# Spreading the per-chunk state product, gating and norm work of the chunk loop across the output matmuls, and emitting the last input-projection evacuation after the first gate loads

A Trainium2 kernel in raw Bass for eight cores, reviewed for correctness before it was run.

## The reference

~~~python
import numpy as np
import jax
import jax.numpy as jnp
def _softmax(x, axis=-1):
    return jax.nn.softmax(x, axis=axis)
def _gelu(x):
    return jax.nn.gelu(x, approximate=True)
def _silu(x):
    return jax.nn.silu(x)
def _sigmoid(x):
    return jax.nn.sigmoid(x)
def _layernorm(x, axis=-1, eps=1e-5):
    m = jnp.mean(x, axis=axis, keepdims=True)
    v = jnp.var(x, axis=axis, keepdims=True)
    return (x - m) / jnp.sqrt(v + eps)
def _scatter_add(tgt, idx, src, axis=0):
    return tgt.at[idx].add(src)
def _segment_sum(src, seg, n):
    return jax.ops.segment_sum(src, seg, n)
kernel_name = 'mk_seq_postln_d1_jaxref_1024_cd08b8'
def setup_inputs(seed: int = 0):
    np.random.seed(seed)
    _w = jnp.asarray
    def _L0_attn_setup():
        import jax, jax.numpy as jnp
        import numpy as np
        D_MODEL = 1024
        EXPAND = 2
        D_INNER = D_MODEL * EXPAND
        C = 8
        B, T = (4, 2048)
        key = jax.random.key(seed)
        ks = jax.random.split(key, 8)
        x = jax.random.normal(ks[0], (B, T, D_MODEL), jnp.float32)
        a = np.log(1.0 / np.exp(np.log(0.999) / C) - 1.0)
        b = np.log(1.0 / np.exp(np.log(0.9) / C) - 1.0)
        omega = (a + (b - a) * jax.random.uniform(ks[1], (1, 1, D_INNER))).astype(jnp.float32)
        s = 0.02
        Win = (jax.random.normal(ks[2], (2 * D_INNER, D_MODEL)) * s).astype(jnp.float32)
        Wl = (jax.random.normal(ks[3], (D_INNER, D_INNER)) * s).astype(jnp.float32)
        bl = jnp.zeros((D_INNER,), jnp.float32)
        Wv = (jax.random.normal(ks[4], (D_INNER, D_INNER)) * s).astype(jnp.float32)
        bv = jnp.zeros((D_INNER,), jnp.float32)
        Wout = (jax.random.normal(ks[5], (D_MODEL, D_INNER)) * s).astype(jnp.float32)
        return dict(x=x, omega=omega, Win=Win, Wl=Wl, bl=bl, Wv=Wv, bv=bv, Wout=Wout)
    _L0_attn_in = _L0_attn_setup()
    def _L0_ffn_setup():
        import jax, jax.numpy as jnp
        import numpy as np
        B, S, D_IN, D_OUT = (16, 4096, 1024, 1024)
        ACT_BITS = 8
        QB = float(2 ** (ACT_BITS - 1) - 1)
        key = jax.random.key(seed)
        k1, k2, k3 = jax.random.split(key, 3)
        x = jax.random.normal(k1, (B, S, D_IN), dtype=jnp.float32)
        ternary_weight = jax.random.randint(k2, (D_OUT, D_IN), 0, 3, dtype=jnp.int32)
        bias = jax.random.normal(k3, (D_OUT,), dtype=jnp.float32)
        act_scale = (jnp.max(jnp.abs(x)) / QB).astype(jnp.float32)
        return {'x': x, 'ternary_weight': ternary_weight, 'bias': bias, 'act_scale': act_scale}
    _L0_ffn_in = _L0_ffn_setup()
    _d = {
        "L0_attn_x": _L0_attn_in["x"],
        "L0_attn_omega": _L0_attn_in["omega"],
        "L0_attn_Win": _L0_attn_in["Win"],
        "L0_attn_Wl": _L0_attn_in["Wl"],
        "L0_attn_bl": _L0_attn_in["bl"],
        "L0_attn_Wv": _L0_attn_in["Wv"],
        "L0_attn_bv": _L0_attn_in["bv"],
        "L0_attn_Wout": _L0_attn_in["Wout"],
        "L0_ffn_ternary_weight": _L0_ffn_in["ternary_weight"],
        "L0_ffn_bias": _L0_ffn_in["bias"],
        "L0_ffn_act_scale": _L0_ffn_in["act_scale"],
    }
    _x0 = _d["L0_attn_x"]
    _d["L0_attn_x"] = jax.random.normal(jax.random.fold_in(jax.random.key(seed), 1), (8, 2048, 1024), dtype=_x0.dtype)
    del _x0
    return _d
def reference(L0_attn_x, L0_attn_omega, L0_attn_Win, L0_attn_Wl, L0_attn_bl, L0_attn_Wv, L0_attn_bv, L0_attn_Wout, L0_ffn_ternary_weight, L0_ffn_bias, L0_ffn_act_scale):
    def _L0_attn_ref(x, omega, Win, Wl, bl, Wv, bv, Wout):
        import jax, jax.numpy as jnp
        import numpy as np
        D_MODEL = 1024
        EXPAND = 2
        D_INNER = D_MODEL * EXPAND
        C = 8
        B, T = (4, 2048)
        xz = jnp.einsum('btd,ed->bte', x, Win)
        xi, z = jnp.split(xz, 2, axis=-1)
        log_lam = -C * jax.nn.softplus(omega) * jax.nn.sigmoid(jnp.einsum('bti,ji->btj', xi, Wl) + bl)
        lam = jnp.exp(log_lam)
        v = jnp.einsum('bti,ji->btj', xi, Wv) + bv
        h0 = xi[:, 0]
        def step(h_prev, inp):
            x_t, v_t, lam_t = inp
            vh = jnp.sum(v_t * h_prev, axis=-1, keepdims=True)
            vv = jnp.sum(v_t * v_t, axis=-1, keepdims=True)
            Qh = h_prev - 2.0 * v_t * (vh / vv)
            h = lam_t * Qh + (1.0 - lam_t) * x_t
            return (h, h)
        xs = (jnp.swapaxes(xi[:, 1:], 0, 1), jnp.swapaxes(v[:, 1:], 0, 1), jnp.swapaxes(lam[:, 1:], 0, 1))
        _, hs = jax.lax.scan(step, h0, xs)
        h = jnp.concatenate([h0[:, None], jnp.swapaxes(hs, 0, 1)], axis=1)
        return jnp.einsum('bti,di->btd', jax.nn.silu(z) * h, Wout)
    def _L0_ffn_ref(x, ternary_weight, bias, act_scale):
        import jax, jax.numpy as jnp
        import numpy as np
        B, S, D_IN, D_OUT = (16, 4096, 1024, 1024)
        ACT_BITS = 8
        QB = float(2 ** (ACT_BITS - 1) - 1)
        scale = jnp.maximum(act_scale, 1e-05)
        x_int = jnp.clip(jnp.round(x / scale), -QB, QB)
        x_dq = jnp.nan_to_num(x_int * scale, nan=0.0, posinf=10000.0, neginf=-10000.0)
        w = ternary_weight.astype(jnp.float32) - 1.0
        return jnp.einsum('bsi,oi->bso', x_dq, w) + bias
    x = L0_attn_x
    x = _layernorm(x + _L0_attn_ref(x, L0_attn_omega, L0_attn_Win, L0_attn_Wl, L0_attn_bl, L0_attn_Wv, L0_attn_bv, L0_attn_Wout), axis=-1)
    x = _layernorm(x + _L0_ffn_ref(x, L0_ffn_ternary_weight, L0_ffn_bias, L0_ffn_act_scale), axis=-1)
    return x
~~~

## The kernel before

This version passed the check below.

~~~python
import numpy as np
import concourse.bass as bass
import concourse.mybir as mybir
from concourse.bass_utils import run_bass_kernel_spmd
F32 = mybir.dt.float32
F32R = mybir.dt.float32r
BF16 = mybir.dt.bfloat16
I32 = mybir.dt.int32
AL = mybir.AluOpType
AF = mybir.ActivationFunctionType
X = mybir.AxisListType.X
ENGS = ("tensor", "vector", "scalar", "gpsimd", "sync")
SEM = {"tensor": "pe", "vector": "dv", "scalar": "ac", "gpsimd": "po"}
D = 1024
N = 2048
T = 2048
L = 128
NIC = N // 128
NDC = D // 128
NCH = T // L
H = 1024
RND = 12582912.0
BASE = 16512
KB = 1024
class Queue:
    def __init__(self):
        self.ops = {e: [] for e in ENGS}
        self.count = {}
        self.seen = {e: {} for e in ENGS}
    def do(self, eng, fn, waits=(), inc=True, sem=None, by=1):
        need = []
        for t in waits:
            if t is None:
                continue
            s, v = t
            if self.seen[eng].get(s, 0) < v:
                need.append((s, v))
                self.seen[eng][s] = v
        tok = None
        s = sem or (SEM[eng] if inc else None)
        if s is not None:
            self.count[s] = self.count.get(s, 0) + by
            tok = (s, self.count[s])
        self.ops[eng].append((fn, tuple(need), s, by))
        return tok
def build():
    nc = bass.Bass("TRN2", target_bir_lowering=False)
    q = Queue()
    def dram(name, shape, dt, kind="Internal"):
        return nc.dram_tensor(name, shape, dt, kind=kind)
    d_xfm = dram("x_fm", [D, T], F32, "ExternalInput")
    d_xtm = dram("x_tm", [T, D], F32, "ExternalInput")
    d_win = dram("w_in", [2 * NIC, 128, D], F32, "ExternalInput")
    d_wl = dram("w_l", [NIC, 128, N], F32, "ExternalInput")
    d_wv = dram("w_v", [NIC, 128, N], F32, "ExternalInput")
    d_wo = dram("w_out", [NIC, 128, D], F32, "ExternalInput")
    d_wf = dram("w_ffn", [D, D], I32, "ExternalInput")
    d_cols = dram("cols", [128, 3 * NIC], F32, "ExternalInput")
    d_bf = dram("b_ffn", [128, D], F32, "ExternalInput")
    d_sc = dram("scal", [128, 1], F32, "ExternalInput")
    d_out = dram("out", [T, D], F32, "ExternalOutput")
    d_xi = dram("xis", [NIC, 128, 2, T], BF16)
    d_z = dram("zs", [NCH, 128, NIC, L], F32)
    d_k = dram("ks", [NCH, 128, NIC, L], F32)
    d_a = dram("as_", [NCH, 128, NIC, L], F32)
    d_w = dram("ws", [NCH, 128, NIC, L], F32)
    d_n = dram("ns", [NCH, 128, NIC, L], F32)
    d_s = dram("ss", [NCH, 128, NIC, L], F32)
    d_wos = dram("wos", [NIC, 128, 2 * D], BF16)
    d_wfs = dram("wfs", [NDC, 128, D], BF16)
    pat = np.zeros((128, H), np.float32)
    pat[:, ::L] = 1.0
    c_id = nc.inline_tensor(np.eye(128, dtype=np.float32), "c_ident")
    c_sl2 = nc.inline_tensor(np.tril(np.full((128, 128), -2.0, np.float32), -1), "c_sl2")
    c_pat = nc.inline_tensor(pat, "c_pat")
    def at(name, shape, dt, kb):
        return nc.alloc_sbuf_tensor_at(name, shape, dt, offset=BASE + int(kb * KB))
    QS = [at("QS%d" % h, [128, H], F32, 196 + 4 * h) for h in range(2)]
    L0 = at("L0", [128, NIC * NCH], F32, 204)
    IDE = at("IDE", [128, 128], F32, 205)
    IDB = at("IDB", [128, 128], BF16, 205.5)
    CSL2 = at("CSL2", [128, 128], F32, 205.75)
    COLS = at("COLS", [128, 3 * NIC], F32, 206.25)
    WOM2 = at("WOM2", [128, NIC], F32, 206.5)
    WOMN = at("WOMN", [128, NIC], F32, 206.5625)
    STATE = at("STATE", [128, NIC], F32, 206.625)
    ST1 = at("ST1", [128, NIC], F32, 206.6875)
    ONE = at("ONE", [128, 1], F32, 206.75)
    SCL = at("SCL", [128, 1], F32, 206.78125)
    RSC = at("RSC", [128, 1], F32, 206.8125)
    VVD = at("VVD", [128, 1], F32, 206.84375)
    DVN = at("DVN", [128, 1], F32, 206.875)
    DVP = at("DVP", [128, 1], F32, 206.90625)
    STT = [at("STT%d" % i, [128, 16], F32, 206.9375 + 0.0625 * i) for i in range(2)]
    BL = COLS[:, 0:NIC]
    BV = COLS[:, NIC:2 * NIC]
    WOM = COLS[:, 2 * NIC:3 * NIC]
    XH = [at("XH%d" % i, [128, T], F32R, 8 * i) for i in range(NDC)]
    XL = [at("XL%d" % i, [128, T], F32R, 64 + 8 * i) for i in range(NDC)]
    XRAW = [at("XRAW%d" % i, [128, T], F32, 128 + 8 * i) for i in range(2)]
    XMSK = at("XMSK", [128, T], I32, 144)
    WRAW = [at("WRAW%d" % i, [128, D], F32, 152 + 4 * i) for i in range(2)]
    WMSK = at("WMSK", [128, D], I32, 160)
    WH = [at("WH%d" % i, [128, D], F32R, 164 + 4 * i) for i in range(2)]
    WL = [at("WL%d" % i, [128, D], F32R, 172 + 4 * i) for i in range(2)]
    XOUT = [at("XOUT%d" % i, [128, 2 * T], BF16, 180 + 8 * i) for i in range(2)]
    ZOUT = [at("ZOUT%d" % i, [128, T], F32, 180 + 8 * i) for i in range(2)]
    ORAW = [at("ORAW%d" % i, [128, D], F32, 128 + 8 * i) for i in range(2)]
    OOUT = [at("OOUT%d" % i, [128, 2 * D], BF16, 132 + 8 * i) for i in range(2)]
    XI_KB = [144, 148]
    for j in range(4):
        XI_KB += [8 * j, 8 * j + 4, 64 + 8 * j, 68 + 8 * j]
    XI_KB = XI_KB[:NIC]
    XI = [at("XI%d" % i, [128, 2 * H], BF16, XI_KB[i]) for i in range(NIC)]
    GRAW = [at("GRAW0", [128, N], F32, 128), at("GRAW1", [128, N], F32, 32)]
    GB = [at("GB0", [128, 2 * N], BF16, 136), at("GB1", [128, 2 * N], BF16, 40),
          at("GB2", [128, 2 * N], BF16, 48)]
    G2KB = [[88 + 4 * i for i in range(7)],
            [116, 120, 124, 56, 60, 152, 156]]
    GT = [[at("G%s%d" % (n, p), [128, H], F32, G2KB[p][i])
           for i, n in enumerate(("LS", "GE", "RE", "NC", "PS", "V", "W"))]
          for p in range(2)]
    PAT = at("PAT", [128, H], F32, 160)
    WO = [at("WO%d" % i, [128, 2 * D], BF16, XI_KB[i]) for i in range(NIC)]
    WFF = at("WFF", [128, NDC * D], BF16, 40)
    K = at("K", [128, NIC * L], F32, 164)
    A = at("A", [128, NIC * L], F32, 172)
    W = at("W", [128, NIC * L], F32, 180)
    NCT = at("NCT", [128, NIC * L], F32, 188)
    LS = at("LS", [128, NIC * L], F32, 128)
    Z = at("Z", [128, NIC * L], F32, 32)
    GHL = [at("GHL%d" % i, [128, 2 * NIC * L], BF16, 88 + 8 * i) for i in range(2)]
    XTM = [at("XTM%d" % i, [128, D], F32, 104 + 4 * i) for i in range(2)]
    R1 = at("R1", [128, D], F32, 112)
    Y1 = [at("Y1%d" % i, [128, D], F32, 116 + 4 * i) for i in range(2)]
    BFN = at("BFN", [128, D], F32, 124)
    OUT = [at("OUT%d" % i, [128, D], F32, 56 + 4 * i) for i in range(2)]
    XNT = at("XNT", [128, D], BF16, 152)
    QB = at("QB", [128, D], BF16, 154)
    PP = [at("PP%d" % i, [128, 256], F32, 156 + i) for i in range(2)]
    XT = [at("XT%d" % i, [128, 128], F32, 158 + 0.5 * i) for i in range(2)]
    SCG = at("SCG", [128, 128], F32, 159)
    UB = at("UB", [128, 128], F32, 159.5)
    pb = [nc.alloc_psum_tensor("pb%d" % i, [128, 512], F32) for i in range(8)]
    free = [None] * 8
    def pe(out, lhsT, rhs, start, stop, waits=(), inc=False):
        return q.do("tensor", lambda e: e.matmul(out, lhsT, rhs, start=start, stop=stop),
                    waits, inc)
    def tr(out, src, ident, waits=(), inc=True):
        return q.do("tensor", lambda e: e.transpose(out, src, ident), waits, inc)
    def dve(fn, waits=()):
        return q.do("vector", fn, waits)
    def act(out, src, func, waits=(), bias=None, scale=None):
        kw = {}
        if bias is not None:
            kw["bias"] = bias
        if scale is not None:
            kw["scale"] = scale
        return q.do("scalar", lambda e: e.activation(out, src, func, **kw), waits)
    def dma(dst, src, sem, waits=(), eng="sync"):
        return q.do(eng, lambda e: e.dma_start(dst, src), waits, sem=sem, by=16)
    def tt(out, a, b, op, waits=()):
        return dve(lambda e: e.tensor_tensor(out, a, b, op), waits)
    t_split_free = [None, None]
    t_raw = [None] * NDC
    t_xh = [None] * NDC
    t_xl = [None] * NDC
    t_wraw = {}
    t_wh = {}
    t_wl = {}
    t_wmm = [None] * (2 * NIC)
    def load_x(dc):
        t_raw[dc] = dma(XRAW[dc % 2][:, :], d_xfm[dc * 128:(dc + 1) * 128, :], "lx%d" % (dc % 2),
                        (t_xl[dc - 2],) if dc > 1 else ())
    def split_x(dc):
        s = dc % 2
        prev = (t_xh[dc - 1], t_xl[dc - 1]) if dc else ()
        t_m = dve(lambda e: e.tensor_scalar(XMSK[:, :], XRAW[s].bitcast(I32)[:, :], -4096, None,
                                            AL.bitwise_and), (t_raw[dc],) + prev)
        msk = XMSK.bitcast(F32)[:, :]
        t_xh[dc] = act(XH[dc][:, :], msk, AF.Copy, (t_m,))
        t_xl[dc] = tt(XL[dc][:, :], XRAW[s][:, :], msk, AL.subtract, (t_m,))
    def load_w(ec):
        t_wraw[ec] = dma(WRAW[ec % 2][:, :], d_win[ec], "lw%d" % (ec % 2),
                         (t_wl[ec - 2],) if ec > 1 else (), eng="sync")
    def split_w(ec):
        s = ec % 2
        prev = (t_wh[ec - 1], t_wl[ec - 1]) if ec else ()
        done = t_wmm[ec - 2] if ec > 1 else None
        t_m = dve(lambda e: e.tensor_scalar(WMSK[:, :], WRAW[s].bitcast(I32)[:, :], -4096, None,
                                            AL.bitwise_and), (t_wraw[ec],) + prev)
        msk = WMSK.bitcast(F32)[:, :]
        t_wh[ec] = act(WH[s][:, :], msk, AF.Copy, (t_m, done))
        t_wl[ec] = tt(WL[s][:, :], WRAW[s][:, :], msk, AL.subtract, (t_m, done))
    def mm_in(ec, dc):
        s = ec % 2
        b0 = 4 * s
        first = tuple(free[b0:b0 + 4]) if dc == 0 else ()
        wh = WH[s][:, dc * 128:(dc + 1) * 128]
        wl = WL[s][:, dc * 128:(dc + 1) * 128]
        tok = None
        for i, (lhs, rhs, ws) in enumerate(((wh, XH, (t_wh[ec], t_xh[dc]) + first),
                                            (wh, XL, (t_xl[dc],)),
                                            (wl, XH, (t_wl[ec],)))):
            for qt in range(4):
                tok = pe(pb[b0 + qt][:, :], lhs, rhs[dc][:, qt * 512:(qt + 1) * 512],
                         dc == 0 and i == 0, dc == NDC - 1 and i == 2,
                         ws if qt == 0 else (), inc=(i == 2 and qt == 3))
        return tok
    t_xst = [None] * NIC
    t_zst = [None] * NIC
    t_out = [None, None]
    def evac_in(ec):
        s = ec % 2
        b0 = 4 * s
        tok = t_wmm[ec]
        w = []
        for qt in range(4):
            ps = pb[b0 + qt][:, :]
            c = slice(qt * 512, (qt + 1) * 512)
            if ec < NIC:
                hi = XOUT[s][:, c]
                lo = XOUT[s][:, T + qt * 512:T + (qt + 1) * 512]
                t_h = act(hi, ps, AF.Copy, (tok, t_out[s]))
                t = tt(lo, ps, hi, AL.subtract, (t_h, t_out[s]))
            else:
                t = act(ZOUT[s][:, c], ps, AF.Silu, (tok, t_out[s]))
            free[b0 + qt] = t
            w.append(t)
        if ec < NIC:
            t_out[s] = t_xst[ec] = dma(
                d_xi[ec], XOUT[s][:, :].rearrange("p (a t) -> p a t", a=2), "so%d" % s, w)
        else:
            t_out[s] = t_zst[ec - NIC] = dma(
                d_z[:, :, ec - NIC, :].rearrange("c p t -> p c t"),
                ZOUT[s][:, :].rearrange("p (c t) -> p c t", c=NCH), "so%d" % s, w)
    t_ocv = [None, None]
    t_ost = [None, None]
    def prep(job):
        s = job % 2
        if job < NIC:
            t_l = dma(ORAW[s][:, :], d_wo[job], "lo%d" % s, (t_ocv[s], t_xl[NDC - 1]))
            hi, lo = OOUT[s][:, 0:D], OOUT[s][:, D:2 * D]
            t_h = act(hi, ORAW[s][:, :], AF.Copy, (t_l, t_ost[s]))
            t_ocv[s] = tt(lo, ORAW[s][:, :], hi, AL.subtract, (t_h, t_ost[s]))
            t_ost[s] = dma(d_wos[job], OOUT[s][:, :], "sw%d" % s, (t_ocv[s],))
        else:
            k = job - NIC
            raw = ORAW[s].bitcast(I32)[:, :]
            t_l = dma(raw, d_wf[k * 128:(k + 1) * 128, :], "lo%d" % s, (t_ocv[s],))
            t_ocv[s] = dve(lambda e: e.tensor_scalar_add(OOUT[s][:, 0:D], raw, -1.0),
                           (t_l, t_ost[s]))
            t_ost[s] = dma(d_wfs[k], OOUT[s][:, 0:D], "sw%d" % s, (t_ocv[s],))
    load_x(0)
    load_w(0)
    load_w(1)
    load_x(1)
    dma(COLS[:, :], d_cols[:, :], "lc")
    dma(SCL[:, :], d_sc[:, :], "lc")
    dma(IDE[:, :], c_id[:, :], "lc")
    t_con = dma(CSL2[:, :], c_sl2[:, :], "lc")
    split_w(0)
    split_x(0)
    split_w(1)
    for dc in range(NDC):
        if dc:
            split_x(dc)
        if dc + 2 < NDC:
            load_x(dc + 2)
        for ec in range(2):
            t_wmm[ec] = mm_in(ec, dc)
        if dc == 3:
            load_w(2)
            load_w(3)
    t_e = act(WOM2[:, :], WOM, AF.Exp, (t_con,))
    t_e = act(WOM2[:, :], WOM2[:, :], AF.Ln, (t_e,), bias=1.0)
    t_e = dve(lambda e: e.tensor_scalar_mul(WOM2[:, :], WOM2[:, :], -8.0), (t_e,))
    t_wom = dve(lambda e: e.tensor_scalar_mul(WOMN[:, :], WOM2[:, :], -1.0), (t_e,))
    t_c = dve(lambda e: e.memset(ONE[:, :], 1.0))
    t_c = dve(lambda e: e.tensor_copy(IDB[:, :], IDE[:, :]), (t_con,))
    t_c = dve(lambda e: e.tensor_scalar_max(SCL[:, :], SCL[:, :], 1e-5), (t_con,))
    t_con2 = dve(lambda e: e.reciprocal(RSC[:, :], SCL[:, :]), (t_c,))
    split_w(2)
    evac_in(0)
    for ec in range(2, 2 * NIC):
        evac_in(ec - 1)
        if ec + 1 < 2 * NIC:
            split_w(ec + 1)
        if ec + 2 < 2 * NIC:
            load_w(ec + 2)
        t_dc = []
        for dc in range(NDC):
            t_wmm[ec] = mm_in(ec, dc)
            t_dc.append(t_wmm[ec])
        if ec - 4 < NIC + NDC and ec >= 4:
            prep(ec - 4)
    t_dcl = t_dc
    evac_in(2 * NIC - 1)
    t_in_pe = t_wmm[2 * NIC - 1]
    t_oall_cv = (t_ocv[0], t_ocv[1], t_ost[0], t_ost[1])
    t_xi = [[None] * NIC for _ in range(2)]
    t_ximm = [None] * NIC
    t_rec = [None] * NIC
    t_graw = {}
    t_gcv = {}
    t_ghi = {}
    t_gmm = {}
    t_gst = [[None] * 5 for _ in range(2)]
    t_gfree = [None, None]
    t_qs = [None, None]
    t_l0 = None
    t_gall = [[], []]
    TILES = [(h, jc, kind) for h in range(2) for jc in range(NIC) for kind in range(2)]
    def load_xi(h, ic):
        if h == 0:
            if ic < 2:
                ws = (t_xl[NDC - 1], t_xh[NDC - 1])
            else:
                ws = (t_dcl[(ic - 2) // 4],)
            ws += (t_xst[ic],)
        else:
            ws = (t_ximm[ic], t_rec[ic])
        t_xi[h][ic] = dma(XI[ic][:, :].rearrange("p (a t) -> p a t", a=2),
                          d_xi[ic][:, :, h * H:(h + 1) * H], "lxi%d" % ic, ws)
    def load_g(n):
        h, jc, kind = TILES[n]
        s = n % 2
        ws = (t_gcv[n - 2],) if n > 1 else (t_oall_cv if s == 0 else (t_dcl[4],))
        t_graw[n] = dma(GRAW[s][:, :], (d_wl, d_wv)[kind][jc], "lg%d" % s, ws)
    def split_g(n):
        s, b = n % 2, n % 3
        if n > 2:
            ws = (t_gmm[n - 3],)
        else:
            ws = (t_oall_cv, (t_dcl[5],), (t_dcl[6],))[n]
        hi, lo = GB[b][:, 0:N], GB[b][:, N:2 * N]
        t_ghi[n] = act(hi, GRAW[s][:, :], AF.Copy, (t_graw[n],) + ws)
        t_gcv[n] = tt(lo, GRAW[s][:, :], hi, AL.subtract, (t_ghi[n],) + ws)
    def mm_gate(n):
        h, jc, kind = TILES[n]
        b = n % 3
        bk = 2 * (n % 4)
        tok = None
        for ic in range(NIC):
            wh = GB[b][:, ic * 128:(ic + 1) * 128]
            wl = GB[b][:, N + ic * 128:N + (ic + 1) * 128]
            for i, (lhs, off, ws) in enumerate((
                    (wh, 0, (t_xi[h][ic],) + ((t_ghi[n], free[bk], free[bk + 1]) if ic == 0 else ())),
                    (wh, H, ()),
                    (wl, 0, (t_gcv[n],) if ic == 0 else ()))):
                for qt in range(2):
                    tok = pe(pb[bk + qt][:, :], lhs, XI[ic][:, off + qt * 512:off + (qt + 1) * 512],
                             ic == 0 and i == 0, ic == NIC - 1 and i == 2,
                             ws if qt == 0 else (), inc=(i == 2 and qt == 1))
            t_ximm[ic] = tok
        t_gmm[n] = tok
    def starts(buf):
        return buf[:, :].rearrange("p (c t) -> p c t", t=L)[:, :, 0]
    def forget(n):
        nonlocal t_l0
        h, jc, _ = TILES[n]
        bk = 2 * (n % 4)
        p = (n // 2) % 2
        gls, gge, gre, gnc, gps, gv, gw = GT[p]
        old = tuple(t_gst[p]) + (t_gfree[p],) + ((t_in_pe,) + tuple(t_out) if n < 4 else ())
        ts = []
        for qt in range(2):
            t = act(gps[:, qt * 512:(qt + 1) * 512], pb[bk + qt][:, :], AF.Sigmoid,
                    (t_gmm[n],) + old, bias=BL[:, jc:jc + 1])
            free[bk + qt] = t
            ts.append(t)
        sc, sn = WOM2[:, jc:jc + 1], WOMN[:, jc:jc + 1]
        t_ls = act(gls[:, :], gps[:, :], AF.Exp, (t, t_wom) + old, scale=sc)
        t_ge = act(gge[:, 1:H], gps[:, 0:H - 1], AF.Exp, (t,), scale=sc)
        t_re = act(gre[:, 1:H], gps[:, 0:H - 1], AF.Exp, (t,), scale=sn)
        hi, lo = XI[jc][:, 0:H], XI[jc][:, H:2 * H]
        t_x = t_rec[jc] = tt(gnc[:, :], hi, lo, AL.add, (t_xi[h][jc],) + old)
        if h == 0:
            t_ls = dve(lambda e: e.memset(gls[:, 0:1], 0.0), (t_ls,))
        t_n = dve(lambda e: e.scalar_tensor_tensor(gnc[:, :], gls[:, :], -1.0, gnc[:, :],
                                                   AL.add, AL.mult), (t_ls, t_x))
        l0 = L0[:, jc * NCH + 8 * h:jc * NCH + 8 * h + 8]
        t_l0 = dve(lambda e: e.tensor_copy(l0, starts(gls)), (t_ls,))
        t_z = dve(lambda e: e.memset(starts(gls), 0.0), (t_l0, t_n))
        t_g0 = dve(lambda e: e.memset(starts(gge), 0.0), (t_ge,))
        t_r0 = dve(lambda e: e.memset(starts(gre), 0.0), (t_re,))
        t_ge = dve(lambda e: e.tensor_tensor_scan(gge[:, :], gge[:, :], PAT[:, :], 0.0,
                                                  AL.mult, AL.add), (t_g0, t_pat))
        t_re = dve(lambda e: e.tensor_tensor_scan(gre[:, :], gre[:, :], PAT[:, :], 0.0,
                                                  AL.mult, AL.add), (t_r0,))
        t_p = dve(lambda e: e.tensor_tensor_scan(gps[:, 1:H], gls[:, 0:H - 1], gnc[:, 0:H - 1], 0.0,
                                                 AL.mult, AL.subtract), (t_z, t_n, t_re))
        t_p = dve(lambda e: e.memset(starts(gps), 0.0), (t_p,))
        return t_ge, t_re, t_p, t_z, t_n
    def values(n, toks):
        t_ge, t_re, t_p, t_z, t_n = toks
        h, jc, _ = TILES[n]
        bk = 2 * (n % 4)
        p = (n // 2) % 2
        gls, gge, gre, gnc, gps, gv, gw = GT[p]
        old = (t_gfree[p],)
        for qt in range(2):
            t = act(gv[:, qt * 512:(qt + 1) * 512], pb[bk + qt][:, :], AF.Identity,
                    (t_gmm[n],) + old, bias=BV[:, jc:jc + 1])
            free[bk + qt] = t
        cs = slice(8 * h, 8 * h + 8)
        def put(dst, buf, sem, tok):
            return dma(dst[cs, :, jc, :].rearrange("c p t -> p c t"),
                       buf[:, :].rearrange("p (c t) -> p c t", t=L), sem + str(p), (tok,))
        t_k = tt(gge[:, :], gv[:, :], gge[:, :], AL.mult, (t, t_ge))
        t_a = tt(gre[:, :], gv[:, :], gre[:, :], AL.mult, (t, t_re))
        t_w = tt(gw[:, :], gls[:, :], gv[:, :], AL.mult, (t, t_z, t_gst[p][2]))
        l0 = L0[:, jc * NCH + 8 * h:jc * NCH + 8 * h + 8]
        t_w = tt(starts(gw), l0, starts(gv), AL.mult, (t_w, t_l0))
        if jc == 0:
            t_qs[h] = tt(QS[h][:, :], gv[:, :], gps[:, :], AL.mult, (t, t_p))
            t_gfree[p] = t_qs[h]
        else:
            t_q = tt(gps[:, :], gv[:, :], gps[:, :], AL.mult, (t, t_p))
            t_gfree[p] = t_qs[h] = tt(QS[h][:, :], QS[h][:, :], gps[:, :], AL.add, (t_q, t_qs[h]))
        t_gst[p] = [put(d_k, gge, "sk", t_k), put(d_a, gre, "sa", t_a), put(d_w, gw, "sv", t_w),
                    put(d_n, gnc, "sn", t_n), put(d_s, gls, "sl", t_z)]
        if jc >= NIC - 2:
            t_gall[h] += t_gst[p]
    t_pat = dma(PAT[:, :], c_pat[:, :], "lp", (t_wh[2 * NIC - 1], t_wl[2 * NIC - 1]))
    load_g(0)
    for ic in range(NIC):
        load_xi(0, ic)
    load_g(1)
    split_g(0)
    split_g(1)
    load_g(2)
    toks = None
    NT = len(TILES)
    for n in range(NT):
        h, jc, kind = TILES[n]
        if n + 2 < NT:
            split_g(n + 2)
        if n + 3 < NT:
            load_g(n + 3)
        mm_gate(n)
        if n == NT // 2 - 1:
            for ic in range(NIC):
                load_xi(1, ic)
        if kind == 0:
            toks = forget(n)
        else:
            values(n, toks)
    t_g_pe = t_gmm[NT - 1]
    def v3(buf):
        return buf[:, :].rearrange("p (c t) -> p c t", t=L)
    t_ld = {}
    t_use = {}
    def load_c(name, buf, src, c, ws):
        t_ld[name, c] = dma(buf[:, :], src[c].rearrange("p i t -> p (i t)"), "c" + name, ws)
    h0 = tuple(t_gall[0])
    h1 = tuple(t_gall[1])
    t_last_st = tuple(t_gst[0]) + tuple(t_gst[1])
    load_c("K", K, d_k, 0, h0 + (t_in_pe, t_out[0], t_out[1]))
    load_c("A", A, d_a, 0, ())
    load_c("W", W, d_w, 0, ())
    load_c("N", NCT, d_n, 0, ())
    load_c("S", LS, d_s, 0, (t_gcv[NT - 2],))
    load_c("Z", Z, d_z, 0, (t_gcv[NT - 1],) + (t_zst[NIC - 1], t_zst[NIC - 2]))
    t_wo = [None] * NIC
    for ic in range(NIC):
        t_wo[ic] = dma(WO[ic][:, :], d_wos[ic], "lwo%d" % ic, (t_ximm[ic], t_rec[ic]) + t_oall_cv)
    t_wff = dma(WFF[:, :].rearrange("p (k n) -> p k n", k=NDC),
                d_wfs[:, :, :].rearrange("k p n -> p k n"), "lwf", (t_g_pe,))
    t_bfn = dma(BFN[:, :], d_bf[:, :], "lbf", t_last_st + (t_gfree[0], t_gfree[1]))
    t_xtm = {}
    def load_xtm(c):
        t_xtm[c] = dma(XTM[c % 2][:, :], d_xtm[c * L:(c + 1) * L, :], "lt%d" % (c % 2),
                       (t_use.get(("R1", c - 2)),))
    load_xtm(0)
    load_xtm(1)
    t_state = None
    t_xt = {}
    t_dvp = {}
    t_prev_ub = None
    t_gam = {}
    t_free5 = None
    t_free6 = None
    t_pp = {}
    def gram(c):
        nonlocal t_free5
        tok = None
        for ic in range(NIC):
            cs = slice(ic * L, (ic + 1) * L)
            tok = pe(pb[5][:, 0:128], K[:, cs], A[:, cs], ic == 0, ic == NIC - 1,
                     (t_ld["K", c], t_ld["A", c], t_free5, free[5], t_g_pe) if ic == 0 else (),
                     inc=ic == NIC - 1)
        t_use["A", c] = tok
        return tok
    chain = {}
    def chain_prep(c, t_gr):
        ps = pb[5][:, 0:128]
        old = t_last_st + (t_gfree[0], t_gfree[1]) if c == 0 else ()
        t = tt(SCG[:, :], ps, IDE[:, :], AL.mult, (t_gr,) + old)
        t = dve(lambda e: e.reduce_sum(VVD[:, :], SCG[:, :], X), (t,))
        t = dve(lambda e: e.reciprocal(DVN[:, :], VVD[:, :]), (t,))
        t_s = dve(lambda e: e.scalar_tensor_tensor(PP[0][:, 0:128], ps, DVN[:, :], CSL2[:, :],
                                                   AL.mult, AL.mult), (t, chain.get("xm")))
        t_dvp[c] = dve(lambda e: e.tensor_scalar_mul(DVP[:, :], DVN[:, :], 2.0),
                       (t_prev_ub,))
        chain.update(s=t_s, c=c, g=t_s)
    def chain_step(k):
        nonlocal t_free5, t_free6
        c = chain["c"]
        if k == 0:
            t = tr(pb[6][:, 128:256], PP[0][:, 0:128], IDE[:, :], (chain["s"], t_free6, free[6]))
            t_a = act(PP[0][:, 128:256], pb[6][:, 128:256], AF.Copy, (t, chain.get("sq")))
            t_x = tt(XT[1][:, :], pb[6][:, 128:256], IDE[:, :], AL.add, (t_a, t_gam.get(c - 1)))
            chain.update(pp=t_a, x=t_x, fr6=(t_x,))
            return
        if k <= 6:
            src, dst = PP[(k - 1) % 2], PP[k % 2]
            ws = (chain["pp"], chain["s"]) + tuple(chain["fr6"])
            n = 256 if k < 6 else 128
            t = pe(pb[6][:, 0:128], src[:, 128:256], src[:, 0:128], True, True, ws, inc=True)
            if k < 6:
                t = pe(pb[6][:, 128:256], src[:, 0:128], src[:, 128:256], True, True, (), inc=True)
            t_new = act(dst[:, 0:n], pb[6][:, 0:n], AF.Copy, (t, chain.get("xm")))
        if k >= 2:
            src = PP[(k - 1) % 2]
            xa, xb = XT[(k - 1) % 2], XT[k % 2]
            t_m = pe(pb[5][:, 128:256], src[:, 0:128], xa[:, :], True, True,
                     (chain["pp"], chain["x"], chain["g"]), inc=True)
            t_x = tt(xb[:, :], pb[5][:, 128:256], xa[:, :], AL.add, (t_m,))
            chain.update(x=t_x, xm=t_m)
            t_free5 = t_x
        if k <= 6:
            chain.update(pp=t_new, fr6=(t_new,), sq=t)
        else:
            t_xt[c] = t_x
            t_free6 = chain["pp"]
    XFIN = XT[1]
    def solve(c):
        nonlocal t_prev_ub
        qs = QS[c // 8][:, (c % 8) * L:(c % 8 + 1) * L]
        col = pb[7][:, 128:129]
        t = pe(col, qs, ONE[:, :], True, c == 0, (t_qs[c // 8], t_prev_ub, t_use.get(("e", c - 1)), free[7], t_con2),
               inc=c == 0)
        if c:
            for ic in range(NIC):
                t = pe(col, K[:, ic * L:(ic + 1) * L], STATE[:, ic:ic + 1], False, ic == NIC - 1,
                       (t_state,) if ic == 0 else (), inc=ic == NIC - 1)
        t_use["K", c] = t
        t_prev_ub = dve(lambda e: e.tensor_scalar(UB[:, :], col.broadcast_to([128, 128]),
                                                  DVP[:, :], None, AL.mult),
                        (t, t_dvp[c], t_gam.get(c - 1)))
        return t_prev_ub
    def gamma(c, t_ub):
        t_gam[c] = pe(pb[7][:, 0:128], UB[:, :], XFIN[:, :], True, True,
                      (t_ub, t_xt[c], t_use.get(("e", c - 1))), inc=True)
    def scan(c):
        nonlocal t_state
        g = pb[7][:, 0:128].unsqueeze(1).broadcast_to([128, NIC, L])
        t_e = t_use["e", c] = tt(v3(W), v3(W), g, AL.mult, (t_gam[c], t_ld["W", c]))
        if c:
            l0 = L0[:, :].rearrange("p (i c) -> p i c", c=NCH)[:, :, c]
            t_s = tt(ST1[:, :], l0, STATE[:, :], AL.mult, (t_state, t_l0))
        t_e = t_use["N", c] = tt(W[:, :], W[:, :], NCT[:, :], AL.add, (t_e, t_ld["N", c]))
        if c:
            t_e = tt(v3(W)[:, :, 0], v3(W)[:, :, 0], ST1[:, :], AL.subtract, (t_e, t_s))
        t_h = t_use["S", c] = dve(lambda e: e.tensor_tensor_scan(
            W[:, :], LS[:, :], W[:, :], 0.0, AL.mult, AL.subtract), (t_e, t_ld["S", c]))
        t_state = dve(lambda e: e.tensor_copy(STATE[:, :], v3(W)[:, :, L - 1]),
                      (t_h, t_use["K", c]))
        t_g = t_use["Z", c] = tt(W[:, :], W[:, :], Z[:, :], AL.mult, (t_h, t_state, t_ld["Z", c]))
        gh, gl = GHL[c % 2][:, 0:N], GHL[c % 2][:, N:2 * N]
        old = (t_use.get(("G", c - 2)),) + (t_last_st if c < 2 else ())
        t_hi = t_use["GH", c] = act(gh, W[:, :], AF.Copy, (t_g,) + old)
        t_use["GL", c] = tt(gl, W[:, :], gh, AL.subtract, (t_hi,) + old)
    def mm_out(c, ic):
        gh = GHL[c % 2][:, ic * L:(ic + 1) * L]
        gl = GHL[c % 2][:, N + ic * L:N + (ic + 1) * L]
        tok = None
        for i, (lhs, off, ws) in enumerate((
                (gh, 0, (t_wo[ic],) + ((t_use["GH", c], t_use.get(("R1", c - 1)), free[0], free[1])
                                       if ic == 0 else ())),
                (gh, D, ()),
                (gl, 0, (t_use["GL", c],) if ic == 0 else ()))):
            for dg in range(2):
                tok = pe(pb[dg][:, :], lhs, WO[ic][:, off + dg * 512:off + (dg + 1) * 512],
                         ic == 0 and i == 0, ic == NIC - 1 and i == 2,
                         ws if dg == 0 else (), inc=(ic == NIC - 1 and i == 2 and dg == 1))
        if ic == NIC - 1:
            t_use["G", c] = tok
    def resid(c):
        t = None
        for dg in range(2):
            cs = slice(dg * 512, (dg + 1) * 512)
            t = tt(R1[:, cs], pb[dg][:, :], XTM[c % 2][:, cs], AL.add,
                   (t_use["G", c], t_xtm[c], t_use.get(("QB", c - 1))))
        t_use["R1", c] = t
    def norm(src, out, slot, tok, old=()):
        st = STT[slot]
        t = dve(lambda e: e.bn_stats(st[:, 0:6], src[:, 0:512]), (tok,))
        t = dve(lambda e: e.bn_stats(st[:, 6:12], src[:, 512:1024]), (tok,))
        t = dve(lambda e: e.bn_aggr(st[:, 12:14], st[:, 0:12]), (t,))
        t = dve(lambda e: e.tensor_scalar_add(st[:, 13:14], st[:, 13:14], 1e-5), (t,))
        t = act(st[:, 14:15], st[:, 13:14], AF.Sqrt, (t,))
        t = dve(lambda e: e.reciprocal(st[:, 15:16], st[:, 14:15]), (t,))
        return dve(lambda e: e.tensor_scalar(out, src[:, :], st[:, 12:13], st[:, 15:16],
                                             AL.subtract, AL.mult), (t,) + old)
    def first_norm(c):
        y = Y1[c % 2][:, :]
        t = t_use["Y", c] = norm(R1, y, 0, t_use["R1", c], (t_use.get(("YU", c - 2)),))
        t = dve(lambda e: e.tensor_scalar(R1[:, :], y, RSC[:, :], 127.0, AL.mult, AL.min),
                (t, t_con2))
        t = dve(lambda e: e.tensor_scalar(R1[:, :], R1[:, :], -127.0, RND, AL.max, AL.add), (t,))
        t_use["QB", c] = dve(lambda e: e.tensor_scalar_add(QB[:, :], R1[:, :], -RND),
                             (t, t_use.get(("TR", c - 1))))
    def turn(c):
        pt = pb[4].bitcast(BF16)
        t = None
        for k in range(NDC):
            t = tr(pt[:, k * 128:(k + 1) * 128], QB[:, k * 128:(k + 1) * 128], IDB[:, :],
                   (t_use["QB", c], t_use.get(("XN", c - 1)), free[4], t_con2) if k == 0 else (),
                   inc=k == NDC - 1)
        t_use["TR", c] = t
        t_use["XN", c] = act(XNT[:, :], pt[:, :], AF.Copy, (t, t_use.get(("F", c - 1))))
    def mm_ffn(c):
        for k in range(NDC):
            for oh in range(2):
                t = pe(pb[2 + oh][:, :], XNT[:, k * 128:(k + 1) * 128],
                       WFF[:, k * D + oh * 512:k * D + (oh + 1) * 512], k == 0, k == NDC - 1,
                       (t_use["XN", c], t_wff, t_use.get(("FE", c - 1)), free[2], free[3])
                       if k == 0 and oh == 0 else (), inc=(k == NDC - 1 and oh == 1))
        t_use["F", c] = t
    nout = 0
    def second_norm(c):
        nonlocal nout
        o = OUT[c % 2]
        for oh in range(2):
            cs = slice(oh * 512, (oh + 1) * 512)
            t = dve(lambda e, cs=cs, oh=oh: e.scalar_tensor_tensor(
                o[:, cs], pb[2 + oh][:, :], SCL[:, :], BFN[:, cs], AL.mult, AL.add),
                (t_use["F", c], t_bfn, t_use.get(("ST", c - 2))))
        t_use["FE", c] = t
        t = t_use["YU", c] = tt(o[:, :], o[:, :], Y1[c % 2][:, :], AL.add, (t, t_use["Y", c]))
        t = norm(o, o[:, :], 1, t)
        t_use["ST", c] = dma(d_out[c * L:(c + 1) * L, :], o[:, :], "out%d" % (c % 2), (t,))
        nout += 1
    t_gr = gram(0)
    chain_prep(0, t_gr)
    for k in range(8):
        chain_step(k)
    for c in range(NCH + 3):
        live = c < NCH
        if live:
            t_ub = solve(c)
            gamma(c, t_ub)
            if c + 1 < NCH:
                load_c("K", K, d_k, c + 1, (t_use["K", c],) + (h1 if c + 1 == 8 else ()))
                load_c("A", A, d_a, c + 1, (t_use["A", c],))
            scan(c)
            if c + 1 < NCH:
                load_c("N", NCT, d_n, c + 1, (t_use["N", c],))
                load_c("S", LS, d_s, c + 1, (t_use["S", c],))
                load_c("Z", Z, d_z, c + 1, (t_use["Z", c],))
                load_c("W", W, d_w, c + 1, (t_use["GH", c], t_use["GL", c]))
        if 0 <= c - 2 < NCH:
            first_norm(c - 2)
        if 0 <= c - 3 < NCH:
            second_norm(c - 3)
        out = 0 <= c - 1 < NCH
        for ic in range(NIC):
            if out:
                mm_out(c - 1, ic)
            if c + 1 < NCH:
                if ic == 5:
                    t_gr = gram(c + 1)
                    chain_prep(c + 1, t_gr)
                if ic >= 8:
                    chain_step(ic - 8)
            if ic == 14 and 0 <= c - 2 < NCH:
                turn(c - 2)
        if out:
            resid(c - 1)
            if c + 1 < NCH:
                load_xtm(c + 1)
        if 0 <= c - 2 < NCH:
            mm_ffn(c - 2)
    q.do("sync", lambda e: e.nop(), (t_use["ST", NCH - 2], t_use["ST", NCH - 1]), inc=False)
    sems = {s: nc.alloc_semaphore(s) for s in sorted(q.count)}
    with nc.Block() as blk:
        def run(eng):
            def body(e):
                for fn, need, s, by in q.ops[eng]:
                    for n, v in need:
                        e.wait_ge(sems[n], v)
                    ins = fn(e)
                    if s is not None:
                        ins.then_inc(sems[s], by)
            return body
        blk.tensor(run("tensor"))
        blk.vector(run("vector"))
        blk.scalar(run("scalar"))
        blk.sync(run("sync"))
    return nc
def host_layout(inputs):
    x = np.asarray(inputs["L0_attn_x"], np.float32)
    Win = np.asarray(inputs["L0_attn_Win"], np.float32)
    Wl = np.asarray(inputs["L0_attn_Wl"], np.float32)
    bl = np.asarray(inputs["L0_attn_bl"], np.float32)
    Wv = np.asarray(inputs["L0_attn_Wv"], np.float32)
    bv = np.asarray(inputs["L0_attn_bv"], np.float32)
    Wout = np.asarray(inputs["L0_attn_Wout"], np.float32)
    om = np.asarray(inputs["L0_attn_omega"], np.float32).reshape(-1)
    tern = np.asarray(inputs["L0_ffn_ternary_weight"], np.int32)
    bias = np.asarray(inputs["L0_ffn_bias"], np.float32)
    sc = np.asarray(inputs["L0_ffn_act_scale"], np.float32).reshape(1, 1)
    w_in = np.ascontiguousarray(
        Win.reshape(32, 128, 8, 128).transpose(0, 3, 2, 1).reshape(32, 128, 1024))
    w_l = np.ascontiguousarray(
        Wl.reshape(16, 128, 16, 128).transpose(0, 3, 2, 1).reshape(16, 128, 2048))
    w_v = np.ascontiguousarray(
        Wv.reshape(16, 128, 16, 128).transpose(0, 3, 2, 1).reshape(16, 128, 2048))
    w_out = np.ascontiguousarray(Wout.T.reshape(16, 128, 1024))
    w_ffn = np.ascontiguousarray(tern.T)
    cols = np.ascontiguousarray(np.concatenate(
        [bl.reshape(16, 128).T, bv.reshape(16, 128).T, om.reshape(16, 128).T], axis=1))
    b_ffn = np.ascontiguousarray(np.broadcast_to(bias, (128, 1024)))
    scal = np.ascontiguousarray(np.broadcast_to(sc, (128, 1)))
    maps = []
    for b in range(x.shape[0]):
        maps.append({
            "x_fm": np.ascontiguousarray(x[b].T),
            "x_tm": np.ascontiguousarray(x[b]),
            "w_in": w_in, "w_l": w_l, "w_v": w_v, "w_out": w_out,
            "w_ffn": w_ffn, "cols": cols, "b_ffn": b_ffn, "scal": scal,
        })
    return maps
def kernel(**inputs):
    maps = host_layout(inputs)
    nc = build()
    res = run_bass_kernel_spmd(nc, maps, core_ids=list(range(8)))
    out = np.stack([np.asarray(res.results[b]["out"], np.float32)
                    for b in range(8)], axis=0)
    return out
~~~

## The change

The change shortens the serial stretch at the start of each chunk. The matmuls of keys against the carried state are cut into six parts and issued one chunk ahead, between the output-projection matmuls. Gating and both layer norms become small jobs, drained one per output step, so that VectorE and ScalarE work overlaps TensorE work and the next chunk's chain. The last input-projection evacuation is emitted after the first gate and `XI` loads, so its store does not hold those loads up on the sync queue.

~~~diff
--- before.py
+++ after.py
@@ -294,9 +294,8 @@
             t_dc.append(t_wmm[ec])
         if ec - 4 < NIC + NDC and ec >= 4:
             prep(ec - 4)
     t_dcl = t_dc
-    evac_in(2 * NIC - 1)
     t_in_pe = t_wmm[2 * NIC - 1]
     t_oall_cv = (t_ocv[0], t_ocv[1], t_ost[0], t_ost[1])
     t_xi = [[None] * NIC for _ in range(2)]
     t_ximm = [None] * NIC
@@ -426,8 +425,9 @@
     load_g(0)
     for ic in range(NIC):
         load_xi(0, ic)
     load_g(1)
+    evac_in(2 * NIC - 1)
     split_g(0)
     split_g(1)
     load_g(2)
     toks = None
@@ -534,26 +534,28 @@
         else:
             t_xt[c] = t_x
             t_free6 = chain["pp"]
     XFIN = XT[1]
-    def solve(c):
+    def dots(c, part):
         nonlocal t_prev_ub
         qs = QS[c // 8][:, (c % 8) * L:(c % 8 + 1) * L]
         col = pb[7][:, 128:129]
-        t = pe(col, qs, ONE[:, :], True, c == 0, (t_qs[c // 8], t_prev_ub, t_use.get(("e", c - 1)), free[7], t_con2),
-               inc=c == 0)
+        t = None
+        if part == 0:
+            t = pe(col, qs, ONE[:, :], True, c == 0,
+                   (t_qs[c // 8], t_prev_ub, t_use.get(("e", c - 1)), free[7], t_con2), inc=c == 0)
         if c:
-            for ic in range(NIC):
+            for ic in range(part * NIC // 6, (part + 1) * NIC // 6):
                 t = pe(col, K[:, ic * L:(ic + 1) * L], STATE[:, ic:ic + 1], False, ic == NIC - 1,
                        (t_state,) if ic == 0 else (), inc=ic == NIC - 1)
-        t_use["K", c] = t
-        t_prev_ub = dve(lambda e: e.tensor_scalar(UB[:, :], col.broadcast_to([128, 128]),
-                                                  DVP[:, :], None, AL.mult),
-                        (t, t_dvp[c], t_gam.get(c - 1)))
-        return t_prev_ub
-    def gamma(c, t_ub):
+        if part == 5 or c == 0:
+            t_use["K", c] = t
+            t_prev_ub = dve(lambda e: e.tensor_scalar(UB[:, :], col.broadcast_to([128, 128]),
+                                                      DVP[:, :], None, AL.mult),
+                            (t, t_dvp[c], t_gam.get(c - 1)))
+    def gamma(c):
         t_gam[c] = pe(pb[7][:, 0:128], UB[:, :], XFIN[:, :], True, True,
-                      (t_ub, t_xt[c], t_use.get(("e", c - 1))), inc=True)
+                      (t_prev_ub, t_xt[c], t_use.get(("e", c - 1))), inc=True)
     def scan(c):
         nonlocal t_state
         g = pb[7][:, 0:128].unsqueeze(1).broadcast_to([128, NIC, L])
         t_e = t_use["e", c] = tt(v3(W), v3(W), g, AL.mult, (t_gam[c], t_ld["W", c]))
@@ -562,17 +564,22 @@
             t_s = tt(ST1[:, :], l0, STATE[:, :], AL.mult, (t_state, t_l0))
         t_e = t_use["N", c] = tt(W[:, :], W[:, :], NCT[:, :], AL.add, (t_e, t_ld["N", c]))
         if c:
             t_e = tt(v3(W)[:, :, 0], v3(W)[:, :, 0], ST1[:, :], AL.subtract, (t_e, t_s))
-        t_h = t_use["S", c] = dve(lambda e: e.tensor_tensor_scan(
+        t_use["S", c] = dve(lambda e: e.tensor_tensor_scan(
             W[:, :], LS[:, :], W[:, :], 0.0, AL.mult, AL.subtract), (t_e, t_ld["S", c]))
         t_state = dve(lambda e: e.tensor_copy(STATE[:, :], v3(W)[:, :, L - 1]),
-                      (t_h, t_use["K", c]))
-        t_g = t_use["Z", c] = tt(W[:, :], W[:, :], Z[:, :], AL.mult, (t_h, t_state, t_ld["Z", c]))
+                      (t_use["S", c], t_use["K", c]))
+    def gated(c):
         gh, gl = GHL[c % 2][:, 0:N], GHL[c % 2][:, N:2 * N]
         old = (t_use.get(("G", c - 2)),) + (t_last_st if c < 2 else ())
-        t_hi = t_use["GH", c] = act(gh, W[:, :], AF.Copy, (t_g,) + old)
-        t_use["GL", c] = tt(gl, W[:, :], gh, AL.subtract, (t_hi,) + old)
+        def first():
+            t_use["Z", c] = tt(W[:, :], W[:, :], Z[:, :], AL.mult,
+                               (t_use["S", c], t_ld["Z", c]))
+            t_use["GH", c] = act(gh, W[:, :], AF.Copy, (t_use["Z", c],) + old)
+        def second():
+            t_use["GL", c] = tt(gl, W[:, :], gh, AL.subtract, (t_use["GH", c],) + old)
+        return first, second
     def mm_out(c, ic):
         gh = GHL[c % 2][:, ic * L:(ic + 1) * L]
         gl = GHL[c % 2][:, N + ic * L:N + (ic + 1) * L]
         tok = None
@@ -595,24 +602,33 @@
                    (t_use["G", c], t_xtm[c], t_use.get(("QB", c - 1))))
         t_use["R1", c] = t
     def norm(src, out, slot, tok, old=()):
         st = STT[slot]
-        t = dve(lambda e: e.bn_stats(st[:, 0:6], src[:, 0:512]), (tok,))
-        t = dve(lambda e: e.bn_stats(st[:, 6:12], src[:, 512:1024]), (tok,))
-        t = dve(lambda e: e.bn_aggr(st[:, 12:14], st[:, 0:12]), (t,))
-        t = dve(lambda e: e.tensor_scalar_add(st[:, 13:14], st[:, 13:14], 1e-5), (t,))
-        t = act(st[:, 14:15], st[:, 13:14], AF.Sqrt, (t,))
-        t = dve(lambda e: e.reciprocal(st[:, 15:16], st[:, 14:15]), (t,))
-        return dve(lambda e: e.tensor_scalar(out, src[:, :], st[:, 12:13], st[:, 15:16],
-                                             AL.subtract, AL.mult), (t,) + old)
+        box = []
+        def stats():
+            dve(lambda e: e.bn_stats(st[:, 0:6], src[:, 0:512]), (tok(),))
+            t = dve(lambda e: e.bn_stats(st[:, 6:12], src[:, 512:1024]))
+            t = dve(lambda e: e.bn_aggr(st[:, 12:14], st[:, 0:12]), (t,))
+            t = dve(lambda e: e.tensor_scalar_add(st[:, 13:14], st[:, 13:14], 1e-5), (t,))
+            box.append(act(st[:, 14:15], st[:, 13:14], AF.Sqrt, (t,)))
+        def apply():
+            t = dve(lambda e: e.reciprocal(st[:, 15:16], st[:, 14:15]), (box[0],))
+            return dve(lambda e: e.tensor_scalar(out, src[:, :], st[:, 12:13], st[:, 15:16],
+                                                 AL.subtract, AL.mult), (t,) + old)
+        return stats, apply
     def first_norm(c):
         y = Y1[c % 2][:, :]
-        t = t_use["Y", c] = norm(R1, y, 0, t_use["R1", c], (t_use.get(("YU", c - 2)),))
-        t = dve(lambda e: e.tensor_scalar(R1[:, :], y, RSC[:, :], 127.0, AL.mult, AL.min),
-                (t, t_con2))
-        t = dve(lambda e: e.tensor_scalar(R1[:, :], R1[:, :], -127.0, RND, AL.max, AL.add), (t,))
-        t_use["QB", c] = dve(lambda e: e.tensor_scalar_add(QB[:, :], R1[:, :], -RND),
-                             (t, t_use.get(("TR", c - 1))))
+        stats, apply = norm(R1, y, 0, lambda: t_use["R1", c], (t_use.get(("YU", c - 2)),))
+        def second():
+            t = t_use["Y", c] = apply()
+            t_use["q", c] = dve(lambda e: e.tensor_scalar(R1[:, :], y, RSC[:, :], 127.0,
+                                                          AL.mult, AL.min), (t, t_con2))
+        def third():
+            t = dve(lambda e: e.tensor_scalar(R1[:, :], R1[:, :], -127.0, RND, AL.max, AL.add),
+                    (t_use["q", c],))
+            t_use["QB", c] = dve(lambda e: e.tensor_scalar_add(QB[:, :], R1[:, :], -RND),
+                                 (t, t_use.get(("TR", c - 1))))
+        return stats, second, third
     def turn(c):
         pt = pb[4].bitcast(BF16)
         t = None
         for k in range(NDC):
@@ -628,59 +644,77 @@
                        WFF[:, k * D + oh * 512:k * D + (oh + 1) * 512], k == 0, k == NDC - 1,
                        (t_use["XN", c], t_wff, t_use.get(("FE", c - 1)), free[2], free[3])
                        if k == 0 and oh == 0 else (), inc=(k == NDC - 1 and oh == 1))
         t_use["F", c] = t
-    nout = 0
     def second_norm(c):
-        nonlocal nout
         o = OUT[c % 2]
-        for oh in range(2):
-            cs = slice(oh * 512, (oh + 1) * 512)
-            t = dve(lambda e, cs=cs, oh=oh: e.scalar_tensor_tensor(
-                o[:, cs], pb[2 + oh][:, :], SCL[:, :], BFN[:, cs], AL.mult, AL.add),
-                (t_use["F", c], t_bfn, t_use.get(("ST", c - 2))))
-        t_use["FE", c] = t
-        t = t_use["YU", c] = tt(o[:, :], o[:, :], Y1[c % 2][:, :], AL.add, (t, t_use["Y", c]))
-        t = norm(o, o[:, :], 1, t)
-        t_use["ST", c] = dma(d_out[c * L:(c + 1) * L, :], o[:, :], "out%d" % (c % 2), (t,))
-        nout += 1
+        def first():
+            for oh in range(2):
+                cs = slice(oh * 512, (oh + 1) * 512)
+                t = dve(lambda e, cs=cs, oh=oh: e.scalar_tensor_tensor(
+                    o[:, cs], pb[2 + oh][:, :], SCL[:, :], BFN[:, cs], AL.mult, AL.add),
+                    (t_use["F", c], t_bfn, t_use.get(("ST", c - 2))))
+            t_use["FE", c] = t
+        def second():
+            t_use["YU", c] = tt(o[:, :], o[:, :], Y1[c % 2][:, :], AL.add,
+                                (t_use["FE", c], t_use["Y", c]))
+        stats, apply = norm(o, o[:, :], 1, lambda: t_use["YU", c])
+        def last():
+            t_use["ST", c] = dma(d_out[c * L:(c + 1) * L, :], o[:, :], "out%d" % (c % 2),
+                                 (apply(),))
+        return first, second, stats, last
     t_gr = gram(0)
     chain_prep(0, t_gr)
     for k in range(8):
         chain_step(k)
+    dots(0, 0)
     for c in range(NCH + 3):
-        live = c < NCH
+        live, ahead = c < NCH, c + 1 < NCH
+        out = 0 <= c - 1 < NCH
         if live:
-            t_ub = solve(c)
-            gamma(c, t_ub)
-            if c + 1 < NCH:
+            gamma(c)
+            if ahead:
                 load_c("K", K, d_k, c + 1, (t_use["K", c],) + (h1 if c + 1 == 8 else ()))
                 load_c("A", A, d_a, c + 1, (t_use["A", c],))
             scan(c)
-            if c + 1 < NCH:
+            if ahead:
                 load_c("N", NCT, d_n, c + 1, (t_use["N", c],))
                 load_c("S", LS, d_s, c + 1, (t_use["S", c],))
-                load_c("Z", Z, d_z, c + 1, (t_use["Z", c],))
-                load_c("W", W, d_w, c + 1, (t_use["GH", c], t_use["GL", c]))
+        jobs = []
+        late = []
+        if live:
+            g1, g2 = gated(c)
+            jobs.append(g1)
+            late.append(g2)
         if 0 <= c - 2 < NCH:
-            first_norm(c - 2)
+            jobs += first_norm(c - 2)
+        jobs += late
         if 0 <= c - 3 < NCH:
-            second_norm(c - 3)
-        out = 0 <= c - 1 < NCH
+            jobs += second_norm(c - 3)
+        jobs = jobs[::-1]
         for ic in range(NIC):
             if out:
                 mm_out(c - 1, ic)
-            if c + 1 < NCH:
-                if ic == 5:
+            if ahead:
+                if ic == 3:
                     t_gr = gram(c + 1)
                     chain_prep(c + 1, t_gr)
-                if ic >= 8:
-                    chain_step(ic - 8)
+                if 5 <= ic < 13:
+                    chain_step(ic - 5)
+                if 6 <= ic < 12:
+                    dots(c + 1, ic - 6)
+            if ic >= 4 and jobs:
+                jobs.pop()()
             if ic == 14 and 0 <= c - 2 < NCH:
                 turn(c - 2)
+        while jobs:
+            jobs.pop()()
+        if live and ahead:
+            load_c("Z", Z, d_z, c + 1, (t_use["Z", c],))
+            load_c("W", W, d_w, c + 1, (t_use["GH", c], t_use["GL", c]))
         if out:
             resid(c - 1)
-            if c + 1 < NCH:
+            if ahead:
                 load_xtm(c + 1)
         if 0 <= c - 2 < NCH:
             mm_ffn(c - 2)
     q.do("sync", lambda e: e.nop(), (t_use["ST", NCH - 2], t_use["ST", NCH - 1]), inc=False)
~~~

## The check

The check is the build for the chip, then a run in the instruction-level simulator with its race detector on. The run must end, and the outputs must be finite and agree with the reference within bounds. The ways it can end:

A. it passes
B. a data race: two accesses to the same memory (SBUF, PSUM or DRAM) that nothing orders, a PSUM bank conflict among them
C. a semaphore race: a wait that different increments can meet, or an increment or clear that is not ordered with a wait and can change what the wait sees
D. deadlock or hang: instructions wait on each other for ever, whether the build finds the cycle, the simulator stops, or the run times out
E. NaN or inf turns up in an output or on the way
F. wrong values: finite, but they differ from the reference by more than the check allows
G. a read of memory that was never written or still holds another tile's data, or an access out of bounds
H. the build refuses the kernel: no space, an operand or instruction that the hardware rules do not allow, or a check of the builder such as low-precision accumulation
I. the chip stops the program with an error

## The review, before the run

**Deadlock.** Every wait names a token returned by an operation emitted earlier, and each engine runs in emission order. The emission order is therefore a valid serial schedule. The real risk is a `.get` that returns nothing because its token does not exist yet, or a wait that was dropped.

**Moved `evac_in(31)`.**
- The earlier loads use `t_dcl`, `t_xst`, `t_oall_cv` and `t_xl`/`t_xh`, all set by then.
- `free[4..7]` and `t_out[1]` are set before `mm_gate`, `forget` and `load_c` read them.
- ScalarE order is unchanged.

**`dots`.** The parts cover 0-2, 2-5, 5-8, 8-10, 10-13 and 13-16, so all 16 blocks appear once, with one start and one stop. Parts run at `ic` 6 to 11.
- Bank 7: part 0 of chunk c+1 waits for `("e", c)`, the read of gamma, and for `t_prev_ub`, the read of the column. No other matmul enters bank 7 before part 5. `gamma(c+1)` waits for the new `t_prev_ub`. There is no bank conflict and no lost partial sum.
- `STATE`: block 0 waits for `t_state` of `scan(c)`. The next copy waits for `t_use["K", c+1]`.
- `K`: `gram(c+1)` at `ic == 3` waits for the load. The reload waits for the last `dots` matmul, which follows the gram on TensorE.
- `UB` and `DVP`: the write waits for `t_gam.get(c)` and `t_dvp[c+1]`, the latter set at `ic == 3`. `DVP` is rewritten only after `t_prev_ub`.

**Chain.** Steps run at `ic` 5 to 12, so `t_xt[c+1]` exists before `gamma(c+1)`. The bank 5 and 6 waits are unchanged.

**Jobs.** At most nine jobs fill slots 4 to 12, and leftovers are drained.
- `QB` is ready at slot 7, before `turn` at 14.
- `FE(c-3)` is set before `mm_ffn(c-2)`.
- `QB(c-2)` is set before `resid(c-1)` overwrites `R1`.
- `YU(c-4)`, `G(c-2)`, `TR(c-3)` and `ST(c-5)` all come from earlier trips.
- `load_c("W", …)` and `load_c("Z", …)` follow the drain, so `GH`, `GL` and `Z` of this chunk exist.
- The `h1` wait stays on the `K` load, ahead of the other chunk-8 loads on sync.
- The second `bn_stats` loses its wait, but the same engine has just waited for that token. `bn_aggr` waits for the later increment.

**Semaphores.** Apart from `lc`, whose four transfers are waited for only as a total, each DMA semaphore still has its next transfer behind a consumer of the previous one. `out0`/`out1` go through `ST(c-2)`, and `cZ` through `t_use["Z", c]`.

**Shapes and numerics.** Operands and summation order match the passing version. The new closures bind per call.

**Least trusted place.** The gating product used to wait on `(t_h, t_state, t_ld["Z", c])`. It now waits on `(t_use["S", c], t_ld["Z", c])`.
- The `STATE` copy reads `v3(W)[:, :, L - 1]`, and the product then rewrites `W` in place.
- For c = 0 to 14, `chain_prep(c+1)` lies between them. Its `reduce_sum` waits on a VectorE token later than the copy, which closes the gap.
- For c = 15 there is no chain. The two instructions are adjacent on VectorE with no semaphore between them.
- This is a write after a read on one in-order engine. The copy streams its inputs before the product starts, so the values are right. The Trainium skill's VectorE page measures stale data for a same-engine read after a write, which is not this case.
- A detector that accepts only semaphores would still report it. No line closes that possibility; only program order on the queue does.

Chances: A 0.56, B 0.36, C 0.01, D 0.01, E 0.01, F 0.02, G 0.01, H 0.01, I 0.01.

Forecast: A

## The result

The version failed with a data race.

~~~text
RaceCondition: Single-core race (core 0)
WRITE(W_151) without proper synchronization with prior op READ(W_151) which is DVE instruction #1349, but this WRITE is only synchronized with DVE instructions through #1348.
Prior Instruction I-15663 : DVE TensorCopy out=[dt.float32@STATE_52_set:[[16, 128], [1, 16]]] in=[dt.float32@W_151_set+127:[[2048, 128], [128, 16]]]  update:S[dv]++1
Current Instruction I-15665 : DVE TensorTensor out=[dt.float32@W_151_set:[[2048, 128], [1, 2048]]] in=[dt.float32@W_151_set:[[2048, 128], [1, 2048]], dt.float32@Z_154_set:[[2048, 128], [1, 2048]]] op=AluOpType.mult  update:S[dv]++1
~~~

## The repair

A later version passed the same check. Against the failing version:

~~~diff
--- before.py
+++ after.py
@@ -574,10 +574,14 @@
         old = (t_use.get(("G", c - 2)),) + (t_last_st if c < 2 else ())
         def first():
             t_use["Z", c] = tt(W[:, :], W[:, :], Z[:, :], AL.mult,
-                               (t_use["S", c], t_ld["Z", c]))
+                               (t_use["S", c], t_state, t_ld["Z", c]))
             t_use["GH", c] = act(gh, W[:, :], AF.Copy, (t_use["Z", c],) + old)
+            if c + 1 < NCH:
+                load_c("Z", Z, d_z, c + 1, (t_use["Z", c],))
         def second():
             t_use["GL", c] = tt(gl, W[:, :], gh, AL.subtract, (t_use["GH", c],) + old)
+            if c + 1 < NCH:
+                load_c("W", W, d_w, c + 1, (t_use["GH", c], t_use["GL", c]))
         return first, second
     def mm_out(c, ic):
         gh = GHL[c % 2][:, ic * L:(ic + 1) * L]
@@ -708,9 +712,6 @@
                 turn(c - 2)
         while jobs:
             jobs.pop()()
-        if live and ahead:
-            load_c("Z", Z, d_z, c + 1, (t_use["Z", c],))
-            load_c("W", W, d_w, c + 1, (t_use["GH", c], t_use["GL", c]))
         if out:
             resid(c - 1)
             if ahead:
~~~

## Which parts matter

Each of these was run through the same check:

- only the part of the repair at lines 577 to 581 (from `(t_use["S", c], t_ld["Z", c]))`) of the failing version: failed with a data race ("RaceCondition: Single-core race (core 0) / WRITE(Z_154) without proper synchronization with prior op WRITE(Z_154) that updates cZ to 32, but this WRITE only waited on cZ >= 16. Both are SDMA packets (numbered per (queue, engine) ring, over the whole run, in the order their producers registered them): prior is packets on HWDGE queue of SP (qSPDynamicHW) engines 0,1,2,3,4,5,6,7,8,9,10,11,12,13,14,15 (#411 on engine 0); current is packets on HWDGE queue of SP (qSPDynamicHW) engines 0,1,2,3,4,5,6,7,8,9,10,11,12,13,14,15 (#413 on engine 0): same ring (engine ")

## Why

The fault is one token dropped from a wait. Before the change, the in-place gating product waited on `(t_h, t_state, t_ld["Z", c])`. In `gated`, `first()` waits only on `(t_use["S", c], t_ld["Z", c])`. `t_state` is the token of the copy `tensor_copy(STATE[:, :], v3(W)[:, :, L - 1])`, which reads column 127 of each block of `W`. The product then writes all of `W`. The scan token `t_use["S", c]` precedes the copy, so it says nothing about the copy having finished reading.

The message can be placed by counting VectorE operations, each of which adds one to `dv`.
- Input phase: 16 for `split_x`, 64 for `split_w`, 6 for constants, 64 for `evac_in`, 24 for `prep`, which is 174.
- Gate phase: 64 for `split_g`, 336 for `forget`, 190 for `values`, which brings the total to 764.
- Chunk phase up to and including the copy of c = 15:
  - 192 for `chain_prep` and `chain_step`, and 16 for `dots`
  - 94 for `scan`, and 30 for `gated`
  - 117 and 108 for the two norms, and 28 for `resid`
  - 585 in all

The sum is 1349, the number the tool gives to the `TensorCopy`. The scan is #1348 and the product #1350. The copy has already waited for 1348, so the product's `S` wait is filtered out by `seen` and only the wait for the Z load remains. Hence "only synchronized with DVE instructions through #1348".

Trips 0 to 14 do not trip the check. There `chain_prep(c + 1)` is queued at `ic == 3` and the first job at `ic == 4`. Its `reduce_sum` waits for the `SCG` product, a `dv` value past the copy. That protection is accidental. In the last live trip, c = 15, `ahead` is false, so the copy and the product are neighbours on the queue.

In the repair, `(t_use["S", c], t_state, t_ld["Z", c])` removes the race. `first()` runs in the same trip as `scan(c)`, so `t_state` is this chunk's copy, and at c = 15 the product waits for `dv` to reach 1349. This is a real ordering, not a silenced check. In earlier trips `seen` already holds a later value, so it adds no wait.

The moved `load_c("Z", …)` and `load_c("W", …)` have nothing to do with this race. At c = 15 both the new guard `c + 1 < NCH` and the old `live and ahead` are false, so neither version issues them there. They only queue the next chunk's loads sooner.

The partial run covers the new wait and the two added loads, without the deletion of the old ones. Each load is then issued twice. In trip 0 the load of chunk 1 inside `first()` takes `cZ` to 32. The old load follows on the same tokens, which reach only `cZ >= 16`, hence the write-against-write report on `Z`. That race belongs to the half-applied repair, and it occurs long before c = 15. The run therefore says nothing for or against the `t_state` wait. Adding `t_state` alone, with the loads left in place, would by this argument be the smallest repair; it was not run.

## On a chip

Harm on a chip is not to be expected from this instance. The code shows that `STATE` written at c = 15 is read by nothing later, and the product's own inputs are ordered by the scan and Z-load waits, so even a spoiled copy could not reach the output. Whether a VectorE write can overtake an earlier VectorE read is not shown; the Trainium skill's page "VectorE: DVE Perf Modes" measures stale data for a same-engine read after a write, and gives no measurement of the opposite order.

## The review in hindsight

The review found the cause exactly: the missing `t_state`, the copy and product as neighbours on VectorE, c = 15 as the only exposed trip, and the chain's `reduce_sum` as cover for the others. It gave B 0.36 and chose A.

The step that went wrong was to weigh the order on hardware against the rule of the check: "This is a write after a read on one in-order engine. The copy streams its inputs before the product starts, so the values are right." Right values do not answer whether the two accesses are ordered by a semaphore. The review itself then wrote "No line closes that possibility; only program order on the queue does", and still let program order decide.

The passing code gave a hint before any run. It carries a token for the same kind of VectorE write after a VectorE read elsewhere: `memset(starts(gls), 0.0), (t_l0, t_n)` waits for the copy that reads `gls`, and the old product waited on `t_state`. A kernel that pays for such waits, plus a diff that removes one, pointed to B.

## What to carry to other kernels

When a straight run of operations is cut into deferred jobs, compare each job's wait list with the old one token by token, including tokens of readers whose buffer is about to be overwritten on the same engine. This race detector reported a same-engine write after a read that only queue order separated.

If a dropped wait is covered by some other instruction in between, check the first and last trips, where that instruction may be absent. When moving a load, delete the old call in the same edit: issuing it twice produced a race of its own here.
